# A change to a kernel

A Trainium2 kernel in Tile. Each change is traced through the code before it is run; then its result is given, and at the end why.

## The inputs

From the reference program:

~~~python
kernel_name = 'mk_flamingo_gated_d2_seqx_r4_f7d096'
~~~

The reference program's inputs, by name, type and shape:

~~~text
x: float32 [1, 2048, 256]
ctx_2048: float32 [1, 1601, 512]
mask_BxS2_if0: int32 [1, 1601]
mask_BxS2_ik0: int32 [1, 1601]
g_xattn: float32 [2]
g_ffn: float32 [2]
L0_xattn_W_in: float32 [256, 256]
L0_xattn_b_in: float32 [256]
L0_xattn_g_res: float32 [256]
L0_xattn_g_init: float32 [512]
L0_ffn_router_w: float32 [256, 8]
L0_ffn_router_b: float32 [8]
L0_ffn_w1: float32 [8, 256, 2048]
L0_ffn_w2: float32 [8, 1024, 256]
L1_xattn_b: float32 [1]
L1_ffn_rw1: float32 [256, 1024]
L1_ffn_rb1: float32 [1024]
L1_ffn_rw2: float32 [1024, 8]
L1_ffn_rb2: float32 [8]
L1_ffn_w1: float32 [8, 256, 1024]
L1_ffn_b1: float32 [8, 1024]
L1_ffn_w2: float32 [8, 1024, 256]
L1_ffn_b2: float32 [8, 256]
~~~

## The kernel

This version passes the check below. Parts that the changes do not touch are left out, as marked.

~~~python
import math
from contextlib import ExitStack
import numpy as np
import concourse.bass as bass
import concourse.tile as tile
from concourse import mybir
from concourse.bass import ds
F32 = mybir.dt.float32
F16 = mybir.dt.float16
I32 = mybir.dt.int32
AF = mybir.ActivationFunctionType
ALU = mybir.AluOpType
# ... lines 13 to 16 left out
P = 128
N = 2048
D = 256
NA = N // P
NP = NA // 2
# ... lines 22 to 25 left out
HC = H0 // P
T0 = NA + E - 1
T1 = 2 * NA + E - 1
# ... lines 29 to 32 left out
BL = [(0, 2), (2, 4), (6, 4), (10, 4), (14, 2)]
# ... lines 34 to 39 left out
NW = 14
# ... lines 41 to 47 left out
        self.at = {}
    def add(self, name, w):
        self.at[name] = (self.n, w)
        self.n += w
C32 = Cols()
for _n, _w in (("id", P), ("ti", P), ("on", P), ("L", P), ("seg", 2 * KC), ("s5", 5 * E), ("s9", 9 * E),
               ("pad", 1), ("e8", E), ("thr", NA), ("k", 40), ("dum", 1), ("sel", 4)):
    C32.add(_n, _w)
C16 = Cols()
for _n, _w in (("id", P), ("ti", P), ("ts", P), ("on", P), ("io", P), ("tok", NA), ("tkm", 2 * NA)):
    C16.add(_n, _w)
def constants():
# ... lines 60 to 75 left out
    put(a, C32, "thr", P * np.arange(NA)[None, :])
# ... lines 77 to 84 left out
    put(h, C16, "tok", k + P * np.arange(NA)[None, :])
    put(h, C16, "tkm", k + P * np.array([a0 + i for a0, na in BL for _ in range(2) for i in range(na)])[None, :] - N)
    return {"cst32": a, "cst16": h}
def body(tc, A, out, upto=4):
    nc = tc.nc
    V, S, G, T = nc.vector, nc.scalar, nc.gpsimd, nc.tensor
    with ExitStack() as root:
# ... lines 92 to 114 left out
        lg = const([P, NA, E], F32, "lg")
# ... lines 116 to 122 left out
        X = {}
        def xa(a):
            return X["t"][a // 2][:, a % 2, :]
# ... lines 126 to 149 left out
        def stats(pool, a, dst):
            s6 = pool.tile([P, 6], F32, name="s6", tag="s6", bufs=3)
            V.bn_stats(s6, xa(a))
            V.bn_aggr(dst[:, a, :], s6)
# ... lines 154 to 160 left out
        def split(dst, src, lo):
            if lo == "G":
                S.activation(src, src, AF.Copy, scale=WS)
                S.activation(dst[0], src, AF.Copy)
                G.tensor_sub(dst[1], src, dst[0])
# ... lines 166 to 168 left out
        def first_max(pool, lgv, tag, m, oh):
            n = lgv.shape[1]
            V.tensor_reduce(m, lgv, AX.X, ALU.max)
            q = pool.tile([P, 8, E], F32, name=f"{tag}q", tag=f"{tag}q")[:, 0:n]
            V.tensor_tensor(q, lgv, m[:, :, None].to_broadcast([P, n, E]), ALU.is_ge)
            V.tensor_tensor(q, q, k32("e8")[:, None, :].to_broadcast([P, n, E]), ALU.mult)
            w = pool.tile([P, 8], F32, name=f"{tag}w", tag=f"{tag}w")[:, 0:n]
            V.tensor_reduce(w, q, AX.X, ALU.max)
            V.tensor_tensor(oh.rearrange("p e a -> p a e"), q, w[:, :, None].to_broadcast([P, n, E]), ALU.is_equal)
        class Slots:
            def __init__(self, pool, tmp, psum, sizes, NT, tag):
                self.tmp, self.psum, self.sizes, self.NT, self.tag = tmp, psum, sizes, NT, tag
                self.n = sum(sizes)
                self.first = [sum(sizes[:g]) for g in range(len(sizes))]
                w = self.n + len(sizes)
                buf = pool.tile([P, E * w], F16, name=f"{tag}buf")
                self.buf = [buf[:, E * (c + g):E * (c + g + n + 1)] for g, (c, n) in enumerate(zip(self.first, sizes))]
# ... lines 186 to 195 left out
            def group(self, g):
                n, c0 = self.sizes[g], self.first[g]
# ... lines 198 to 211 left out
                V.tensor_reduce(rk, z.rearrange("p e a -> p a e"), AX.X, ALU.add)
# ... lines 213 to 217 left out
                for c in range(0, n, 4):
                    w = min(4, n - c)
                    V.tensor_tensor(self.ohr[:, c0 + c:c0 + c + w], k16("io")[:, None, :].to_broadcast([P, w, P]), self.tr[:, 1, s + 1 + c:s + 1 + c + w, None].to_broadcast([P, w, P]), ALU.is_equal)
# ... lines 221 to 225 left out
            def tiles(self, scr):
# ... lines 227 to 230 left out
                cmp = self.carve(E, NA)
                V.tensor_tensor(cmp, pt[:, :, None].to_broadcast([P, E, NA]), k32("thr")[:, None, :].to_broadcast([P, E, NA]), ALU.is_gt)
                te = self.carve(E)
                V.tensor_reduce(te, cmp, AX.X, ALU.add)
                self.si = self.carve(E)
                V.tensor_tensor_scan(self.si, k32("on")[:, 0:E], te, 0.0, ALU.mult, ALU.add)
# ... lines 237 to 239 left out
                for g, n in enumerate(self.sizes):
                    s = self.first[g] + g
                    z = self.carve(E, n + 1)
                    V.tensor_tensor(z, self.buf[g].rearrange("p (e a) -> p e a", e=E), se[:, :, None].to_broadcast([P, E, n + 1]), ALU.mult)
                    V.tensor_reduce(self.tf[:, s:s + n + 1], z.rearrange("p e a -> p a e"), AX.X, ALU.add)
                V.tensor_add(self.tf, self.tf, self.tr[:, 0])
            def oht(self, dst, g):
                n, s = self.sizes[g], self.first[g] + g + 1
                V.tensor_tensor(dst, k16("io")[:, None, 0:self.NT].to_broadcast([P, n, self.NT]), self.tf[:, s:s + n, None].to_broadcast([P, n, self.NT]), ALU.is_equal)
            def experts(self, keep):
                NT = self.NT
                ce = self.carve(NT, E)
                V.tensor_tensor(ce, k32("k")[:, 0:NT, None].to_broadcast([P, NT, E]), self.si[:, None, :].to_broadcast([P, NT, E]), ALU.is_ge)
                cf = self.carve(NT)
                V.tensor_reduce(cf, ce, AX.X, ALU.add)
                ek = keep.tile([P, NT], I32, name=f"{self.tag}ek")
                V.tensor_scalar(ek, cf, float(E - 1), None, ALU.min)
                return ek
            def places(self, keep):
                out_ = keep.tile([P, self.n], I32, name=f"{self.tag}posc")
                pf = self.carve(self.n)
                for g, n in enumerate(self.sizes):
                    s, c = self.first[g] + g + 1, self.first[g]
# ... lines 263 to 269 left out
        def slot_weights(slots, keep, pwf, oht, o3, scale, tag):
# ... lines 271 to 275 left out
            for c0, m in o3:
                for z in range(2):
                    G.tensor_tensor(m[:, :, z, :], oht(c0, m.shape[1]), p16[:, z, c0:c0 + m.shape[1], None].to_broadcast([P, m.shape[1], NT]), ALU.mult)
# ... lines 279 to 282 left out
            ws = keep.tile([P, NT], F32, name=f"{tag}ws")
# ... lines 284 to 289 left out
                return self.pool.tile([P, 512], F32, name=name, tag="stg", bufs=self.bufs)
# ... lines 291 to 313 left out
        def stage1(keep, wA):
            with ExitStack() as st:
                sp = Staging(st.enter_context(tc.tile_pool(name="w0s1", bufs=1)), 12)
                w1p = st.enter_context(tc.tile_pool(name="s1", bufs=1))
                w2p = st.enter_context(tc.tile_pool(name="s1b", bufs=2))
                w3p = st.enter_context(tc.tile_pool(name="s1c", bufs=3))
                ps2 = st.enter_context(tc.tile_pool(name="s1p", bufs=2, space=PSUM))
                ps1 = st.enter_context(tc.tile_pool(name="s1q", bufs=1, space=PSUM))
                cx = w1p.tile([P, NW, 2 * D], F32, name="cx")
# ... lines 323 to 331 left out
                def load(shape, src, name):
                    t = w1p.tile(shape, F32, name=name)
                    nc.sync.dma_start(t, src)
                    return t
                wu = w1p.tile([P, 512], F16, name="wu")
# ... lines 337 to 339 left out
                G.memset(mrow, 0)
# ... lines 341 to 345 left out
                bin_ = load([P, D], A["L0_xattn_b_in"].partition_broadcast(P), "bin_")
                def load_x(j0, j1):
                    for j in range(j0, j1):
                        nc.sync.dma_start(X["t"][j], rows2(A["x"][0], j))
# ... lines 350 to 353 left out
                G.memset(cx[96:P, NW - 1, :], 0.0)
# ... lines 355 to 360 left out
                load_x(2, NP)
# ... lines 362 to 365 left out
                gb = w1p.tile([P, D], F32, name="gb")
                G.tensor_scalar(gb, gin, tg[:, 0:1], BCO, ALU.mult, ALU.mult)
                G.tensor_scalar(bin_, bin_, tg[:, 0:1], None, ALU.mult)
                def weave(*threads):
                    threads = [list(t) for t in threads]
                    while any(threads):
                        for t in threads:
                            if t:
                                t.pop(0)()
                def run_all(*threads):
                    for t in threads:
                        for f in t:
                            f()
                def inv_sqrt(v, s1, s2, n, tag, out_, scale=None):
                    w, s, r, q = (w2p.tile([P, n], F32, name=f"{tag}{c}", tag=f"{tag}{c}") for c in "wsrq")
                    def first():
                        V.tensor_scalar(w, v(), s1, s2, ALU.mult, ALU.add)
                        S.activation(s, w, AF.Sqrt)
                    todo = [first, lambda: V.reciprocal(r, s), lambda: V.tensor_mul(q, w, r), lambda: V.tensor_mul(q, q, r),
                            lambda: V.tensor_scalar(q, q, -0.5, 1.5, ALU.mult, ALU.add)]
                    if scale is None:
                        return todo + [lambda: V.tensor_mul(out_, r, q)]
                    return todo + [lambda: V.scalar_tensor_tensor(out_, r, scale, q, ALU.mult, ALU.mult)]
# ... lines 389 to 396 stand in the diff
                def ctx_gain(g, h):
                    cv = cx[:, GR[g][0] + 2 * h:GR[g][0] + 2 * h + 2, 0:D]
                    G.tensor_tensor(cv, cv, gb[:, None, :].to_broadcast([P, 2, D]), ALU.mult)
                def ctx_norm(g):
                    g0, g1 = GR[g][0], GR[g][1] if g < 2 else NW
                    m = g1 - g0
                    ri = w2p.tile([P, m], F32, name="ri", tag=f"ri{m}")
                    def fill(f):
                        n = GR[f][1] - GR[f][0]
                        Ls[f] = w2p.tile([P, 4, P], F32, name="Ls", tag="Ls")
                        dts[f] = w2p.tile([P, 4, D], F32, name="dt", tag="dt", bufs=3)
                        V.tensor_tensor(Ls[f][:, 0:n], k32("L")[:, None, :].to_broadcast([P, n, P]), ri[:, GR[f][0] - g0:GR[f][1] - g0, None].to_broadcast([P, n, P]), ALU.mult)
                    return inv_sqrt(lambda: ss[:, g0:g1], 1.0 / (2 * D), EPS, m, f"c{m}", ri) + [lambda f=f: fill(f) for f in range(g, g + 1 if g < 2 else 4)]
                pds = {}
                def ctx_mm(g, h):
                    pd = pds[g, h] = ps2.tile([P, 2, D], F32, name="pd", tag="pd")
                    for i in range(2):
                        T.matmul(pd[:, i, :], Ls[g][:, 2 * h + i, :], cx[:, GR[g][0] + 2 * h + i, 0:D], start=True, stop=True)
                def ctx_out(g, h):
                    g0, g1 = GR[g]
                    dt_ = dts[g]
                    done = S.activation(dt_[:, 2 * h:2 * h + 2, :], pds.pop((g, h)), AF.Copy)
                    if 2 * h + 2 < g1 - g0:
                        return done
                    i0, i1 = g0, g1
# ... lines 422 to 424 left out
                    if g1 == NW:
# ... lines 426 to 429 left out
                wt = w1p.tile([P, 2, D], F32, name="wt")
                wg = w1p.tile([P, 2, D], F32, name="wg")
                ws_ = w1p.tile([P, 2], F32, name="ws_")
# ... lines 433 to 438 left out
                proj = [lambda: V.tensor_tensor(wg, wn, gr[:, None, :].to_broadcast([P, 2, D]), ALU.mult),
                        lambda: V.tensor_reduce(ws_, wg, AX.X, ALU.add),
# ... lines 441 to 444 left out
                plug = w1p.tile([P, NA], I32, name="plug")
                def plugs():
                    def tile_(shape, dt, name):
                        return w1p.tile(shape, dt, name=name)
# ... lines 449 to 452 left out
                    bf, ohh, ohl = tile_([P, 2, KC], F16, "bf"), tile_([P, KC, NA], F16, "ohh"), tile_([P, KC, P], F16, "ohl")
                    bd, bs, be, pl = tile_([P, NA], F16, "bd"), tile_([P, NA], F32, "bs"), tile_([P, NA], F16, "be"), tile_([P, NA], F32, "pl")
# ... lines 455 to 465 left out
                    def rows(c):
                        w = min(4, KC - c)
                        V.tensor_tensor(ohl[:, c:c + w], k16("io")[:, None, :].to_broadcast([P, w, P]), bf[:, 1, c:c + w, None].to_broadcast([P, w, P]), ALU.is_equal)
                    def place():
                        p = M["t"] = misc("pct")
                        for c in range(KC):
                            T.matmul(p[:, 0:NA], ohl[:, c, :], ohh[:, c, :], start=(c == 0), stop=(c == KC - 1))
                    def cumulate():
                        V.tensor_sub(be, bs, bd)
                        p = M["u"] = misc("pcu")
                        T.matmul(p[:, 0:NA], k16("ti"), bd, start=True, stop=False)
                        T.matmul(p[:, 0:NA], k16("on"), be, start=False, stop=True)
                    return [turn,
# ... lines 479 to 493 left out
                            lambda: V.tensor_tensor(ohh, k16("io")[:, None, 0:NA].to_broadcast([P, KC, NA]), bf[:, 0, :, None].to_broadcast([P, KC, NA]), ALU.is_equal),
                            lambda: rows(0), lambda: rows(4), lambda: rows(8), lambda: rows(12), place,
                            lambda: V.tensor_scalar(bd, M["t"][:, 0:NA], 1.0, None, ALU.min),
                            lambda: V.tensor_tensor_scan(bs, k32("on")[:, 0:NA], bd, 0.0, ALU.mult, ALU.add),
                            cumulate,
                            lambda: V.tensor_scalar(pl, M["u"][:, 0:NA], -1.0, 0.0, ALU.add, ALU.max),
                            lambda: V.tensor_scalar(plug, pl, float(NK - 1), None, ALU.min)]
                rwc = w1p.tile([P, 2, 32], F32, name="rwc")
                def router_weights():
                    prs = ps1.tile([P, 512], F32, name="prs", tag="misc")
                    for k in range(2):
                        T.matmul(prs[:, 0:E], k32("on"), rw[:, k, :], start=(k == 0), stop=(k == 1))
                    rws = w1p.tile([P, E], F32, name="rws")
                    V.memset(rwc, 0.0)
                    V.tensor_scalar(rws, prs[:, 0:E], 1.0 / D, None, ALU.mult)
                    V.tensor_tensor(rwc[:, :, 0:E], rw, rws[:, None, :].to_broadcast([P, 2, E]), ALU.subtract)
                mv = w1p.tile([P, NA, 2], F32, name="mv")
                mv2 = w1p.tile([P, NA, 2], F32, name="mv2")
                rg = w1p.tile([P, NA], F32, name="rg")
                def transposed(j, tag):
                    pt = ps2.tile([P, 2, 2, P], F32, name="pt", tag="pt")
                    for a in range(2):
                        for k in range(2):
                            T.transpose(pt[:, a, k, :], X["t"][j][:, a, P * k:P * k + P], ident)
                    xt = w2p.tile([P, 2, 2, P], F32, name=tag, tag="xt", bufs=4)
                    S.activation(xt, pt, AF.Copy)
# ... lines 520 to 526 stand in the diff
                    xts[j] = transposed(j, "xt1")
                def x_mm(j):
                    ph = phs[j] = ps2.tile([P, 2, D], F32, name="ph", tag="ph")
                    for b in range(2):
                        for k in range(2):
                            T.matmul(ph[:, b, :], xts[j][:, b, k, :], wt[:, k, :], start=(k == 0), stop=(k == 1))
                def x_add(j):
                    for b in range(2):
                        a = 2 * j + b
                        done = V.scalar_tensor_tensor(xa(a), phs[j][:, b, :], rg[:, a:a + 1], xa(a), ALU.mult, ALU.add)
                    return done
                slots = Slots(w1p, w2p, lambda name: ps1.tile([P, 512], F32, name=name, tag="misc"), G0, CAP0, "r0")
                m0 = w1p.tile([P, NA], F32, name="m0")
                r2 = w1p.tile([P, NA], F32, name="r2")
                plts = {}
                def gather(a):
                    G.indirect_dma_start(out=xa(a), out_offset=None, in_=dep[:, :], in_offset=bass.IndirectOffsetOnAxis(ap=plug[:, a:a + 1], axis=0), compute_op=ALU.add)
                def l_turn(j):
                    xts[j] = transposed(j, "xt2")
                def l_stats(a):
                    stats(w3p, a, mv2)
                def l_mm(g):
                    n, j0 = G0[g], slots.first[g] // 2
# ... lines 550 to 558 left out
                def l_gain(g):
                    a0, a1 = slots.first[g], slots.first[g] + G0[g]
                    return inv_sqrt(lambda: mv2[:, a0:a1, 1], 1.0, EPS, a1 - a0, f"l2{g}", r2[:, a0:a1])
                def l_pick(g):
                    a0, n = slots.first[g], G0[g]
                    lv = lg[:, a0:a0 + n, :]
                    V.tensor_tensor(lv.rearrange("p (q b) e -> p b q e", b=2), plts[g].rearrange("p b (q e) -> p b q e", e=32)[:, :, :, 0:E], r2[:, a0:a0 + n].rearrange("p (q b) -> p b q", b=2)[:, :, :, None].to_broadcast([P, 2, n // 2, E]), ALU.mult)
                    V.tensor_tensor(lv, lv, rb[:, None, :].to_broadcast([P, n, E]), ALU.add)
                    pick0(slots, g, m0)
                def l_out(g):
                    a0, n = slots.first[g], G0[g]
                    nb = w2p.tile([P, 8], F32, name="nb", tag="nb")[:, 0:n]
                    V.scalar_tensor_tensor(nb, mv2[:, a0:a0 + n, 0], -1.0, r2[:, a0:a0 + n], ALU.mult, ALU.mult)
                    for j in range(a0 // 2, (a0 + n) // 2):
                        xn = w2p.tile([P, 2, D], F32, name="xn2", tag="xn", bufs=3)
                        for b in range(2):
                            a = 2 * j + b
                            S.activation(xn[:, b, :], xa(a), AF.Identity, scale=r2[:, a:a + 1], bias=nb[:, a - a0:a - a0 + 1])
                        stored.append(nc.sync.dma_start(rows2(xn_d, j), xn))
# ... lines 578 to 585 left out
                        ctx_mm(g, h)
                        ctx_out(g, h)
                def squares(i0, i1):
                    for i in range(i0, i1):
                        ctx_square(i)
                def wl(n):
                    for _ in range(n):
                        if wloads:
                            wloads.pop(0)()
                def sp_(n=1):
                    for _ in range(n):
                        if splits:
                            splits.pop(0)()
                            wl(1)
                plug_ = plugs()
                pwu = ps1.tile([P, 512], F32, name="pwu", tag="plt")
                EN = mybir.EngineType
                with tc.manual_schedule(engines={EN.DVE, EN.Activation, EN.PE, EN.Pool, EN.SP}):
# ... lines 604 to 612 stand in the diff
                    dummies(DUM[1])
                    run_all(plug_[5:9])
                    squares(0, 2)
                    ctx_gain(0, 0)
                    run_all(xg_[1:])
                    squares(2, 4)
                    ctx_gain(0, 1)
                    run_all(proj[0:5])
                    c0 = ctx_norm(0)
                    c0[0]()
                    dummies(DUM[2])
                    proj[5]()
                    weave(c0[1:], plug_[9:13])
                    squares(4, 6)
                    ctx_gain(1, 0)
                    squares(6, 8)
                    ctx_gain(1, 1)
                    x_mm(0)
                    ctx_mm(0, 0)
                    ctx_mm(0, 1)
                    run_all(plug_[13:16])
                    c1 = ctx_norm(1)
                    c1[0]()
                    run_all(plug_[16:18])
                    run_all(c1[1:])
                    squares(8, 10)
                    ctx_gain(2, 0)
                    squares(10, 12)
                    ctx_gain(2, 1)
                    ctx_out(0, 0)
                    ctx_out(0, 1)
                    squares(12, 14)
                    ctx_gain(3, 0)
# ... lines 646 to 715 stand in the diff
            return Q0, stored, rt
        def finish():
            for j in range(NP):
# ... lines 719 to 724 stand in the diff
            first_max(slots.tmp, lg[:, a], "a0", m[:, a], slots.one_hot(g))
            slots.group(g)
        def route0(slots, pool, keep, m, gen):
            n, NT = NA, slots.NT
            slots.tiles(pool.tile([P, 1024], F32, name="scr0"))
            oht = pool.tile([P, n, NT], F16, name="oht0")
            o2 = pool.tile([P, n, NT], F16, name="o20")
            px = slots.psum("px")
            for g, c0 in enumerate(slots.first):
                cs = slice(c0, c0 + G0[g])
                slots.oht(oht[:, cs], g)
                V.tensor_tensor(o2[:, cs], oht[:, cs], k16("tok")[:, cs, None].to_broadcast([P, G0[g], NT]), ALU.mult)
                for c in range(c0, c0 + G0[g]):
                    T.matmul(px[:, 0:NT], slots.ohr[:, c, :], o2[:, c, :], start=(c == 0), stop=(c == n - 1))
            idx = keep.tile([P, NT], I32, name="idx")
            routed = V.tensor_copy(idx, px[:, 0:NT])
            with tc.issue_after(routed.ins):
                ek = slots.experts(keep)
            if not gen:
                overflow(slots.si, NT)
            dl = pool.tile([P, n, E], F32, name="dl")
            sc = pool.tile([P, n], F32, name="sc0")
            with tc.issue_after(routed.ins):
                V.tensor_tensor(dl, lg, m[:, :, None].to_broadcast([P, n, E]), ALU.subtract)
                S.activation(dl, dl, AF.Exp)
                V.tensor_reduce(sc, dl, AX.X, ALU.add)
                V.reciprocal(sc, sc)
                V.tensor_scalar(sc, sc, tg[:, 2:3], PS, ALU.mult, ALU.mult)
            o3 = pool.tile([P, n, 2, NT], F16, name="o30")
            wsl = slot_weights(slots, keep, sc, lambda c, k: oht[:, c:c + k], [(0, o3)], 1.0 / (PS * WS), "w0")
            return idx, ek, wsl, slots.places(keep), routed
        def moe0(l0, rt, wA, wB, sp, W0, NT, tag, extra, stored):
            mp = l0.enter_context(tc.tile_pool(name="m0" + tag, bufs=1))
            m2 = l0.enter_context(tc.tile_pool(name="m0b" + tag, bufs=2))
            U = {}
            idx, ek, wsl, posc, routed = rt
# ... lines 761 to 763 left out
            def quarter(q):
                wq.append(Quarter(q, wA, wB, sp))
                todo.extend(lambda e=e: wq[q].unit(e, "VG"[e % 2]) for e in range(E))
            todo, kt = [], []
            wq = [W0] if W0 else []
            if not W0:
                quarter(0)
                while todo:
                    todo.pop(0)()
            def fetch(k):
                evs[k] = nc.values_load(ek[0:1, k:k + 1], engines=[PE], min_val=0, max_val=E - 1)
                xg = m2.tile([P, D], F32, name="xg", tag="xg", bufs=3)
                G.indirect_dma_start(out=xg, out_offset=None, in_=xn_d[:, :], in_offset=bass.IndirectOffsetOnAxis(ap=idx[:, k:k + 1], axis=0))
# ... lines 777 to 782 left out
                xs.append(t)
                ya.append(mp.tile([P, D], F32, name=f"ya{k}"))
# ... lines 785 to 817 left out
            for i in range(len(items) + 2):
                if i < len(items):
# ... lines 820 to 824 left out
                    if k == 2 and q == NQ - 1:
                        U["u1"] = [load_u1(wA, sp, 0, "w1t", todo, True), None]
                        U["u2"] = [[load_u2(wA, sp, 0, 0, "w2t", todo), None], [None, None]]
                        todo[:] = [f for pair in zip(todo[:E], todo[E:]) for f in pair]
                    for _ in range(1 if q < NQ - 1 and k % 2 else 2 if q == NQ - 1 else 0):
                        if todo and k > 2:
                            with tc.issue_after(routed.ins):
                                todo.pop(0)()
                    if (q, k) == (1, 3) and not tag:
                        with tc.issue_after(stored.ins):
                            for j in range(NP):
                                nc.sync.dma_start(rows2(x1_d, j), X["t"][j])
# ... lines 837 to 845 left out
            assert not todo
            for a in range(NA):
                G.indirect_dma_start(out=xa(a), out_offset=None, in_=y_d[0:NT * P, :], in_offset=bass.IndirectOffsetOnAxis(ap=posc[:, a:a + 1], axis=0), compute_op=ALU.add)
            return U
        def load_u1(pool, sp, hh, tag, todo, mix=False):
# ... lines 851 to 856 left out
            todo += [lambda e=e: unit(e) for e in range(E)]
            return t
        def load_u2(pool, sp, hh, r, tag, todo, lo="V"):
# ... lines 860 to 864 left out
            todo += [lambda e=e: unit(e) for e in range(E)]
            return t
        def keys_prep(xp):
            KT = xp.tile([P, NH, KT_ * P], F16, name="KT")
            Vt = xp.tile([P, KT_, D], F32, name="Vt")
            def emit(pa, m2, sp):
# ... lines 871 to 885 left out
                def one_hot():
                    koh = [sp("koh").bitcast(F16).rearrange("p (c t) -> p c t", t=P) for _ in range(2)]
                    for c in range(0, KC, 4):
                        w = min(4, KC - c)
                        V.tensor_tensor(koh[c // 8][:, c % 8:c % 8 + w], k16("io")[:, None, :].to_broadcast([P, w, P]), H["kf"][:, 1, c:c + w, None].to_broadcast([P, w, P]), ALU.is_equal)
                    ksl = t1([P, KC, 2, KT_], F16, "ksl")
                    for z in range(2):
                        V.tensor_tensor(ksl[:, :, z, :], k16("io")[:, None, 0:KT_].to_broadcast([P, KC, KT_]), H["kf"][:, 0, :, None].to_broadcast([P, KC, KT_]), ALU.is_equal)
                    V.tensor_tensor(ksl[:, :, 0, :], ksl[:, :, 0, :], k16("tok")[:, 0:KC, None].to_broadcast([P, KC, KT_]), ALU.mult)
# ... lines 895 to 915 left out
                def fill(k):
                    kg = sp("kg")
                    G.indirect_dma_start(out=kg, out_offset=None, in_=A["ctx_2048"][0], in_offset=bass.IndirectOffsetOnAxis(ap=H["kidx"][:, k:k + 1], axis=0))
                    kc = sp("kc").bitcast(F16).rearrange("p (h c d) -> p h c d", c=4, d=HD)
                    kv = kg[:, 0:D].rearrange("p (h d) -> p h d", d=HD)
                    G.tensor_copy(kc[:, :, 0, :], kv)
                    G.tensor_sub(kc[:, :, 1, :], kv, kc[:, :, 0, :])
                    G.tensor_copy(kc[:, :, 2, :], kc[:, :, 0, :])
                    G.memset(kc[:, :, 3, :], 0.0)
                    G.memset(kc[:, :, 3, 0:2], 1.0)
                    G.tensor_copy(kc[:, :, 3, 2:4], H["b16"][:, None, :, k].to_broadcast([P, NH, 2]))
                    G.tensor_copy(Vt[:, k, :], kg[:, D:])
# ... lines 928 to 933 left out
                todo = [slots, one_hot, index]
                for k in range(KT_):
                    todo += [lambda k=k: fill(k), lambda k=k: turn(k, 0), lambda k=k: turn(k, 4)]
                return todo
            return KT, Vt, emit
        def attend_packed(ctx, KT, Vt, R, idle):
            kp = ctx.enter_context(tc.tile_pool(name="a1", bufs=1))
# ... lines 941 to 946 left out
            for i in range(4):
# ... lines 948 to 950 left out
                m32s.append(t)
            mv3 = kp.tile([P, NA, 2], F32, name="mv3")
            QTs = {}
            def queries(qb):
                todo = []
                a0, na = BL[qb]
# ... lines 957 to 959 left out
                def head():
                    for a in range(a0, a0 + na):
                        stats(k2, a, mv3)
                    r = rsqrt_v(k2, mv3[:, a0:a0 + na, 1], EPS, na, "l3")
                    V.tensor_scalar(r, r, HD ** -0.5, None, ALU.mult)
                    nb = k2.tile([P, na], F32, name="nb3", tag="nb3")
                    V.scalar_tensor_tensor(nb, mv3[:, a0:a0 + na, 0], -1.0, r, ALU.mult, ALU.mult)
                    hold["r"], hold["nb"] = r, nb
                def prep(i):
                    a = a0 + i
                    lo = V if qb < 2 else G
                    q32 = k2.tile([P, NH, HD], F32, name="q32", tag="q32")
                    r, nb = hold["r"][:, i:i + 1], hold["nb"][:, i:i + 1]
                    lo.tensor_scalar(q32.rearrange("p h d -> p (h d)"), xa(a), r, nb, ALU.mult, ALU.add)
                    qc = k2.tile([P, NH, 3, HD], F16, name="qc", tag="qc")
                    S.activation(qc[:, :, 0:2, :], xa(a).rearrange("p (h d) -> p h d", d=HD)[:, :, None, :].to_broadcast([P, NH, 2, HD]), AF.Identity, scale=r, bias=nb)
# ... lines 976 to 982 left out
                def maxima(i, h):
                    sa = pA.tile([P, 512], F32, name="sa", tag="A")
                    T.matmul(sa, QT[0:96, h, P * i:P * i + P], KT[0:96, h, :], start=True, stop=True)
                    V.tensor_reduce(hold[i][:, h:h + 1], sa, AX.X, ALU.max, negate=True)
# ... lines 987 to 993 left out
                todo.append(head)
                for i in range(na):
                    todo.append(lambda i=i: prep(i))
                for g in range(2):
                    for i in range(na):
                        for h in range(4 * g, 4 * g + 4):
                            todo.append(lambda i=i, h=h: maxima(i, h))
                        todo.append(lambda i=i, g=g: turn(i, g))
                return todo
# ... lines 1003 to 1008 left out
            def score(qb, g, k):
                QT, n = QTs[qb], P * BL[qb][1]
                for t in range(2):
# ... lines 1012 to 1017 left out
                    if k == 1:
                        ps = k2.tile([P, 2, QB], F32, name="ps", tag="ps")[:, :, 0:n]
                        G.tensor_add(ps, pes[qb, g, 0, t], pe)
                        sums[qb, g, t] = ps
                    elif k > 1:
                        ps = sums[qb, g, t]
                        G.tensor_add(ps, ps, pe)
            def weigh(qb, g, k):
# ... lines 1026 to 1032 left out
                if k == KT_ - 1:
                    ot = k2.tile([P, QB], F32, name="ot", tag="ot")[:, 0:n]
                    S.activation(ot, pos_.pop((qb, g)), AF.Copy)
                    late.append((qb, g, ot))
            def wind_up(qb, g, ot):
                a0, na = BL[qb]
# ... lines 1039 to 1041 left out
                    T.matmul(pl[HD * j:HD * (j + 1), :], k32("on")[:, 0:HD], sums[qb, g, j // 2][:, j % 2, :], start=True, stop=True, tile_position=(0, HD * j))
# ... lines 1043 to 1053 left out
                on = k2.tile([P, 4, 4, HD], F32, name="on", tag="on", bufs=1)[:, 0:na]
                V.tensor_tensor(on, qo.rearrange("p i (j d) -> p i j d", d=HD), rl.rearrange("p (i j) -> p i j", j=4)[:, :, :, None].to_broadcast([P, na, 4, HD]), ALU.mult)
                for i in range(na // 2):
                    xv = X["t"][a0 // 2 + i][:, :, P * g:P * g + P]
# ... lines 1058 to 1079 left out
        def attend_any(ctx):
            gp = ctx.enter_context(tc.tile_pool(name="g1", bufs=1))
            g2 = ctx.enter_context(tc.tile_pool(name="g2", bufs=2))
# ... lines 1083 to 1094 left out
            for c in range(KC):
                n = min(P, NK - P * c)
                kg = g2.tile([P, 2 * D], F32, name="kgg", tag="kgg")
# ... lines 1098 to 1105 left out
            mvg = gp.tile([P, NA, 2], F32, name="mvg")
            for a in range(NA):
                stats(g2, a, mvg)
            r = rsqrt_v(gp, mvg[:, :, 1], EPS, NA, "lg")
            V.tensor_scalar(r, r, HD ** -0.5, None, ALU.mult)
            for a in range(NA):
                q32 = g2.tile([P, D], F32, name="qg", tag="qg")
                V.tensor_scalar(q32, xa(a), mvg[:, a, 0:1], r[:, a:a + 1], ALU.subtract, ALU.mult)
# ... lines 1114 to 1116 left out
                qT = g2.tile([P, 2, P], F32, name="qT", tag="qT")
                V.tensor_copy(qT, pt)
                og = g2.tile([P, D], F32, name="og", tag="og")
                for h in range(NH):
# ... lines 1121 to 1125 left out
                    L = g2.tile([P, NKP], F32, name="Lg", tag="Lg")
                    V.scalar_tensor_tensor(L, sc_.rearrange("p a b -> p (a b)")[:, 0:NKP], kany, am, ALU.mult, ALU.add)
                    nm = g2.tile([P, 1], F32, name="nm", tag="nm")
                    V.tensor_reduce(nm, L, AX.X, ALU.max, negate=True)
                    ls = g2.tile([P, 1], F32, name="ls", tag="ls")
                    S.activation(L, L, AF.Exp, bias=nm, accum_out=ls)
                    V.reciprocal(ls, ls)
                    PT_ = g2.tile([P, KC, P], F32, name="PTg", tag="PTg", bufs=1)
# ... lines 1134 to 1143 left out
                V.scalar_tensor_tensor(xa(a), og, tg[:, 1:2], xa(a), ALU.mult, ALU.add)
        class Router:
            def __init__(self, ctx, keep, NT, tag):
                rp = ctx.enter_context(tc.tile_pool(name="b1" + tag, bufs=1))
# ... lines 1148 to 1150 left out
                self.lg1 = rp.tile([P, NA, E], F32, name="lg1")
                self.g1 = rp.tile([P, 2, 2, H0], F16, name="g1")
                self.g2 = rp.tile([P, HC, 32], F32, name="g2")
# ... lines 1154 to 1156 left out
                self.mv4 = rp.tile([P, NA, 2], F32, name="mv4")
                self.NT, self.tag = NT, tag
                self.slots = Slots(rp, self.r2, lambda name: self.pT.tile([P, 512], F32, name=name, tag="T"), [2 * na for _, na in BL], NT, "r1" + tag)
                self.pw = rp.tile([P, 2 * NA], F32, name="pw")
            def setup(self):
                r2 = self.r2
                g1, g2, br = self.g1, self.g2, self.br
                def first():
                    G.memset(g2, 0.0)
                    G.memset(self.ones, 1.0)
                    nc.sync.dma_start(g2[:, :, 0:E], A["L1_ffn_rw2"].rearrange("(c p) e -> p c e", p=P))
                    V.tensor_scalar(g2, g2, 0.5 / WS, None, ALU.mult)
                    nc.sync.dma_start(self.rb2, A["L1_ffn_rb2"].partition_broadcast(P))
                    b32 = self.scratch("b32")[0:33]
                    G.memset(b32, 0.0)
                    for r in (0, 32):
                        nc.sync.dma_start(b32[r:r + 1, :], A["L1_ffn_rb1"][None, :])
                    V.tensor_scalar(br, b32, WS, None, ALU.mult)
                    V.scalar_tensor_tensor(br[32:33], b32[32:33], WS, br[32:33], ALU.mult, ALU.subtract)
                    zr = self.scratch("zr")[:, 0:D]
                    G.memset(zr, 0.0)
                    nc.sync.dma_start(xm_d[N:N + P, :], zr)
                    nc.sync.dma_start(acc[N:N + P, :], zr)
                def part(k):
                    s = self.scratch("g1s")
                    nc.sync.dma_start(s, A["L1_ffn_rw1"][P * k:P * (k + 1), :])
                    for c in range(0, H0, 512):
                        split([g1[:, w, k, c:c + 512] for w in range(2)], s[:, c:c + 512], "G")
                return [first, lambda: part(0), lambda: part(1)]
            def block(self, qb):
                r2, pT, pA, mv4 = self.r2, self.pT, self.pA, self.mv4
                a0, na = BL[qb]
                n = P * na
                asl = slice(a0, a0 + na)
                H = {}
                def head():
                    for a in range(a0, a0 + na):
                        stats(r2, a, mv4)
# ... lines 1195 to 1198 left out
                    for jj in range(na // 2):
                        nc.sync.dma_start(rows2(acc, a0 // 2 + jj), X["t"][a0 // 2 + jj])
                def prep(jj):
                    j = a0 // 2 + jj
                    xn = r2.tile([P, 2, D], F32, name="xn4", tag="xn4")
                    for b in range(2):
                        i = 2 * jj + b
                        S.activation(xn[:, b, :], xa(2 * j + b), AF.Identity, scale=H["r"][:, i:i + 1], bias=H["nb"][:, i:i + 1])
# ... lines 1207 to 1216 left out
                def chunk(c):
                    xT = H["xT"]
                    ph = pA.tile([P, QB], F32, name="ph", tag="A")[:, 0:n]
                    T.matmul(ph, self.br[:, P * c:P * c + P], self.ones[:, 0:n], start=True, stop=False)
                    mm3(ph, [[self.g1[:, w, k, P * c:P * c + P] for k in range(2)] for w in range(2)], [[xT[:, x, k, 0:n] for k in range(2)] for x in range(2)], start=False)
# ... lines 1222 to 1226 left out
                def batch(b):
                    pg = pT.tile([P, QB], F32, name="pg", tag="T")[:, 0:n]
                    for q in range(4):
                        c = 4 * b + q
                        T.matmul(pg[32 * q:32 * q + 32, :], self.g2[:, c, :], H[c], start=True, stop=True, tile_position=(0, 32 * q))
# ... lines 1232 to 1236 left out
                def last():
# ... lines 1238 to 1241 left out
                    V.tensor_reduce(lr, pt.rearrange("p i (q e) -> p i e q", q=4)[:, :, 0:E, :], AX.X, ALU.add)
                    V.tensor_tensor(self.lg1[:, asl, :], lr, self.rb2[:, None, :].to_broadcast([P, na, E]), ALU.add)
                todo = [head] + [lambda jj=jj: prep(jj) for jj in range(na // 2)]
                for c in range(HC):
                    todo.append(lambda c=c: chunk(c))
                    if c == 4:
                        todo.append(lambda: batch(0))
# ... lines 1249 to 1257 left out
                def weight():
                    pw = self.pw[:, 2 * a0:2 * (a0 + na)]
# ... lines 1260 to 1266 left out
                todo += [lambda: batch(1), last, pick, lambda: self.slots.group(qb), weight]
                return todo
            def finish(self, keep):
# ... lines 1270 to 1274 left out
                for g0, g1 in parts:
                    c0 = slots.first[g0]
                    k = sum(slots.sizes[g0:g1])
                    m = self.scratch("oh2").bitcast(F16)[:, 0:k * 2 * NT].rearrange("p (c z k) -> p c z k", z=2, k=NT)
                    ohp.append((c0, m))
                    for g in range(g0, g1):
                        n, c = slots.sizes[g], slots.first[g]
                        v = m[:, c - c0:c - c0 + n]
                        slots.oht(v[:, :, 1, :], g)
                        V.tensor_tensor(v[:, :, 0, :], v[:, :, 1, :], k16("tkm")[:, c:c + n, None].to_broadcast([P, n, NT]), ALU.mult)
# ... lines 1285 to 1291 left out
                idx = keep.tile([P, NT], I32, name="idx1")
                routed = V.tensor_tensor(idx, xf, px[:, 0:NT], ALU.add)
                ek = slots.experts(keep)
# ... lines 1295 to 1297 left out
                wsl = slot_weights(slots, keep, self.pw, lambda c, k: dict(ohp)[c][:, :, 1, :], o3, 1.0 / PS, "w1")
                wsw = keep.tile([P, NT], F32, name="wsw")
                V.tensor_scalar(wsw, wsl, 1.0 / WS, None, ALU.mult)
                return idx, ek, wsl, wsw, routed
        def moe1(st, rt, U, wA, NT, tag):
            wC = st.enter_context(tc.tile_pool(name="wC" + tag, bufs=1))
            idx, ek, wsl, wsw, routed = rt
            mp = st.enter_context(tc.tile_pool(name="m1" + tag, bufs=1))
# ... lines 1306 to 1310 left out
            def fetch(k, hh):
# ... lines 1312 to 1319 left out
                if hh == 0:
                    xg = m2.tile([P, D], F32, name="xg", tag="xg", bufs=2 if tag else 3)
                    G.indirect_dma_start(out=xg, out_offset=None, in_=xm_d[:, :], in_offset=bass.IndirectOffsetOnAxis(ap=idx[:, k:k + 1], axis=0))
# ... lines 1323 to 1346 left out
            def down(k, hh):
# ... lines 1348 to 1357 left out
                G.indirect_dma_start(out=acc[:, :], out_offset=bass.IndirectOffsetOnAxis(ap=idx[:, k:k + 1], axis=0), in_=yb, in_offset=None, compute_op=ALU.add)
            items = [(k, hh) for hh in range(2) for k in range(NT)]
            todo = []
            fetch(0, 0)
            for i in range(len(items) + 2):
                if i < len(items):
# ... lines 1364 to 1366 left out
                    if i == 2:
                        u1[1] = load_u1(wC, sp, 1, "u11", todo)
                        u2[1] = [load_u2(wC, sp, 1, r, "u21", todo) for r in range(2)]
                    if 2 <= i and todo:
                        with tc.issue_after(routed.ins):
                            todo.pop(0)()
# ... lines 1373 to 1377 left out
        def run(gen):
            tag = "g" if gen else ""
            with ExitStack() as base:
                keep = base.enter_context(tc.tile_pool(name="keep" + tag, bufs=1))
                wA = base.enter_context(tc.tile_pool(name="wA" + tag, bufs=1))
                with ExitStack() as mid:
                    xp = mid.enter_context(tc.tile_pool(name="xp" + tag, bufs=1))
                    X["t"] = [xp.tile([P, 2, D], F32, name=f"x{j}") for j in range(NP)]
                    W0 = KT = Vt = emit = stored = None
                    if gen:
                        for j in range(NP):
                            nc.sync.dma_start(X["t"][j], rows2(x1_d, j))
                        with ExitStack() as rs:
                            rp = rs.enter_context(tc.tile_pool(name="rt0", bufs=1))
                            pps = rs.enter_context(tc.tile_pool(name="rt0p", bufs=2, space=PSUM))
                            slots = Slots(rp, rp, lambda name: pps.tile([P, 512], F32, name=name, tag="rt"), G0, T0, "q0")
                            m0 = rp.tile([P, NA], F32, name="m0")
                            for g in range(len(G0)):
                                pick0(slots, g, m0)
                            rt = route0(slots, rp, keep, m0, True)
                    else:
                        W0, stored, rt = stage1(keep, wA)
                        V.tensor_scalar(kany, ktot, 0.5, None, ALU.is_gt)
                        kfew = keep.tile([1, 1], F32, name="kfew")
# ... lines 1402 to 1408 left out
                    with ExitStack() as l0:
                        wB = l0.enter_context(tc.tile_pool(name="wB" + tag, bufs=1))
                        sp = Staging(l0.enter_context(tc.tile_pool(name="w0s" + tag, bufs=1)), 6)
                        U = moe0(l0, rt, wA, wB, sp, W0, T0 if gen else CAP0, tag, emit, stored)
                    if upto == 2:
                        return finish()
                    with ExitStack() as ax:
# ... lines 1416 to 1419 left out
                        R = Router(ax, keep, T1 if gen else CAP1, tag)
                        if gen:
# ... lines 1422 to 1425 left out
                            todo = []
                            U["u2"][0][1] = load_u2(wA, sp, 0, 1, "w2t", todo)
                            for f in todo:
# ... lines 1429 to 1432 left out
                        else:
                            idle = R.setup()
                            U["u2"][0][1] = load_u2(wA, sp, 0, 1, "w2t", idle, "G")
                            attend_packed(ax, KT, Vt, R, idle)
                        rt = R.finish(keep)
                    if upto == 3:
                        return finish()
                moe1(base, rt, U, wA, T1 if gen else CAP1, tag)
# ... lines 1441 to 1469 left out
~~~

## The check

Each version is built for the chip and then run in the instruction-level simulator with its race detector on. The run must end, and the outputs must be finite and agree with the reference within bounds. A version can fail by a data race, a semaphore race, a deadlock, NaN or inf, wrong values, a read of memory that it has not written, or a refusal by the build. The simulator fills memory that was never written with NaN and refuses most reads of bytes that still belong to an earlier tile. Tile gives a tile its slot at its first write; tiles of one tag take their slots in the order in which the code first writes them, while other ready work may be reordered; a deadlock over slots is found when the kernel is built.

## Change 1, to the kernel above

~~~diff
--- before.py
+++ after.py
@@ -389,8 +389,8 @@
                 ss = w1p.tile([P, NW], F32, name="ss")
                 GR = [(0, 4), (4, 8), (8, 12), (12, NW)]
                 Ls, dts = {}, {}
-                def add_bias(j):
-                    G.tensor_tensor(X["t"][j], X["t"][j], bin_[:, None, :].to_broadcast([P, 2, D]), ALU.add)
+                def add_bias(j, eng=G):
+                    eng.tensor_tensor(X["t"][j], X["t"][j], bin_[:, None, :].to_broadcast([P, 2, D]), ALU.add)
                 def ctx_square(i):
                     jk = w2p.tile([P, 2 * D], F16, name="jk", tag="jk")
                     S.activation(jk, cx[:, i, :], AF.Square, accum_out=ss[:, i:i + 1])
@@ -520,7 +520,16 @@
                     return xt
                 xts, phs = {}, {}
                 def x_stats(a0, a1):
-                    return [lambda a=a: stats(w3p, a, mv) for a in range(a0, a1)]
+                    todo, s6 = [], {}
+                    def first(a):
+                        s6[a] = w3p.tile([P, 6], F32, name="s6", tag="s6")
+                        V.bn_stats(s6[a], xa(a))
+                    for a in range(a0, a1 + 1):
+                        if a < a1:
+                            todo.append(lambda a=a: first(a))
+                        if a > a0:
+                            todo.append(lambda a=a: V.bn_aggr(mv[:, a - 1, :], s6[a - 1]))
+                    return todo
                 def x_gain(a0, a1):
                     return inv_sqrt(lambda: mv[:, a0:a1, 1], 1.0 + EPS, EPS * EPS, a1 - a0, "l1", rg[:, a0:a1], tg[:, 0:1])
                 def x_turn(j):
@@ -604,9 +613,9 @@
                     dummies(DUM[0])
                     run_all(plug_[0:4])
                     xs_ = x_stats(0, 4)
-                    run_all(xs_[0:2])
+                    run_all(xs_[0:3])
                     x_turn(0)
-                    run_all(plug_[4:5], xs_[2:4])
+                    run_all(plug_[4:5], xs_[3:])
                     x_turn(1)
                     xg_ = x_gain(0, 4)
                     xg_[0]()
@@ -646,70 +655,81 @@
                     x_mm(1)
                     ctx_mm(1, 0)
                     ctx_mm(1, 1)
-                    run_all(plug_[18:21])
+                    run_all(plug_[18:21], x_stats(4, 6))
                     c2 = ctx_norm(2)
                     c2[0]()
                     x_add(0)
                     ctx_out(1, 0)
-                    weave(c2[1:])
+                    run_all(c2[1:])
                     x_turn(2)
                     ctx_out(1, 1)
+                    plug_[21]()
                     dummies(DUM[3])
                     wl(WL[0])
                     ctx(2)
                     ctx(3)
                     wl(12 - WL[0])
                     x_add(1)
-                    run_all(plug_[21:])
-                    run_all(x_stats(4, 8))
-                    run_all(x_gain(4, 8))
+                    add_bias(0)
+                    add_bias(1)
+                    run_all(plug_[22:24], x_stats(6, 8))
                     x_turn(3)
-                    for j in range(4):
-                        add_bias(j)
                     x_mm(2)
+                    g1 = x_gain(4, 8)
+                    weave(g1, plug_[24:])
+                    add_bias(2)
+                    add_bias(3)
                     x_mm(3)
+                    x_turn(4)
+                    for a in range(4):
+                        gather(a)
                     run_all(x_stats(8, 12))
-                    x_turn(4)
                     x_turn(5)
-                    x_add(2)
-                    run_all(x_gain(8, 12))
-                    add_bias(4)
-                    add_bias(5)
+                    g2 = x_gain(8, 12)
+                    g2[0]()
                     x_mm(4)
-                    x_add(3)
-                    run_all(x_stats(12, 16))
-                    run_all(x_gain(12, 16))
+                    weave(g2[1:], x_stats(12, 16))
                     x_turn(6)
                     x_turn(7)
-                    add_bias(6)
-                    add_bias(7)
                     x_mm(5)
+                    g3 = x_gain(12, 16)
+                    g3[0]()
+                    x_add(2)
+                    gather(4)
+                    gather(5)
+                    run_all(g3[1:])
+                    sp_(1)
+                    x_add(3)
+                    gather(6)
+                    gather(7)
+                    x_mm(6)
+                    router_weights()
+                    for j in range(4, NP):
+                        add_bias(j, V)
                     x_add(4)
-                    sp_()
-                    x_mm(6)
-                    x_add(5)
-                    sp_()
+                    gather(8)
+                    gather(9)
                     x_mm(7)
-                    x_add(6)
-                    sp_()
-                    x_add(7)
-                    router_weights()
-                    for a in range(NA):
-                        gather(a)
-                    sp_()
                     g = 0
                     for a in range(NA):
                         l_stats(a)
                         if a % 2:
                             l_turn(a // 2)
+                        if a in (1, 3, 5):
+                            j = 5 + a // 2
+                            x_add(j)
+                            gather(2 * j)
+                            gather(2 * j + 1)
                         if a in (7, 11, 15):
                             run_all(l_gain(g))
                             l_mm(g)
                             l_pick(g)
                             g += 1
-                        sp_()
+                        if a in SPA:
+                            sp_()
+                rt = route0(slots, w1p, keep, m0, False)
+                with tc.issue_after(rt[4].ins):
                     sp_(24)
-                rt = route0(slots, w1p, keep, m0, False)
                 for g in range(len(G0)):
                     l_out(g)
                 stored = stored[-1]
@@ -719,6 +739,7 @@
                 nc.sync.dma_start(rows2(acc, j), X["t"][j])
         G0 = (8, 4, 4)
         WL = (6,)
+        SPA = (0, 2, 4, 6, 8, 9, 10, 11, 12, 13, 14)
         DUM = (30, 10, 24, 6)
         def pick0(slots, g, m):
             a = slice(slots.first[g], slots.first[g] + G0[g])
~~~

### Trace

1. Diff, in order.
   - `add_bias` gains `eng=G`. It writes `X["t"][j]` and reads `bin_`.
   - `x_stats` becomes a skewed list of `bn_stats`/`bn_aggr` on tag `s6` in `w3p`, with no explicit `bufs`.
   - The slices become `xs_[0:3]` and `xs_[3:]`.
   - The scheduled tail is reordered: `x_mm`/`x_add` (PSUM tag `ph`), `x_turn` (tags `pt`, `xt`), `x_gain` (tags `l1*`), `plug_`, `gather`, `router_weights` (PSUM tag `misc`), `add_bias(j, V)` and `sp_`.
   - `route0` now precedes `sp_(24)`, which sits under `issue_after(rt[4].ins)`.
   - `SPA` is a new constant.

2. `x_stats(0, 4)` by hand gives first0; first1, aggr0; first2, aggr1; first3, aggr2; aggr3, which is 8 items. `xs_[0:3]` runs first0, first1, aggr0 and `xs_[3:]` runs the other five. Does tag `s6` run out? `w3p` has `bufs=3` and at most two `s6` tiles are live, so each new `bn_stats` finds a slot whose `bn_aggr` was already written. `l_stats` uses the same tag with `bufs=3`. This closes.

3. Is `add_bias` on Vector legal? All three operands are F32 in SBUF from partition 0, with broadcast only on a free dimension. Is raw `x` still what `x_turn` and `x_stats` see? Biases 0 and 1 follow `xs_`, `x_turn(0)` and `x_turn(1)`. Biases 2 and 3 follow `x_stats(6, 8)` and `x_turn(3)`. Biases 4 to 7 follow `x_stats(12, 16)` and `x_turn(7)`. The mean and variance come from the same values as before. Adding bias before `x_add` for j = 2 to 7 is also the old order. Nothing is wrong here.

4. Gather coverage: 0..3, then 4,5 after `x_add(2)`, 6,7 after `x_add(3)`, and 8,9 after `x_add(4)`. In the loop, a = 1, 3, 5 gives j = 5, 6, 7 and gathers 10 to 15. `l_stats(10)` comes at a = 10, after its gather at a = 1, and `l_stats(14)` follows the gather at a = 5. Each block is gathered once and each `x_add` runs once. `plug` is written by the last item of `plug_`, inside `weave(g1, plug_[24:])`, before `gather(0)`. The pieces `[18:21]`, `[21]`, `[22:24]`, `[24:]` tile the list. The writer of `dep` is in left-out lines, but `ctx(3)` still stands before the gathers.

5. Tag `xt` has 4 slots. `x_turn(4)` takes xt0 (read by `x_mm(0)`), `x_turn(7)` takes xt3 (read by `x_mm(3)`), and `l_turn(0..3)` take those of `x_mm(4..7)`. All of those reads are written earlier in the code. `x_mm(7)` also precedes `l_turn(0)`, so `xts[j]` is not overwritten too soon.

6. Tag `ph`: `ps2` is `tile_pool(name="s1p", bufs=2, space=PSUM)`, and `ps2.tile([P, 2, D], F32, name="ph", tag="ph")` is 2048 bytes per partition, one bank. So there are two slots. The old code always wrote `x_add(j)` before `x_mm(j+2)`. New trips:
   - ph2 takes ph0's slot after `x_add(0)`, and ph3 takes ph1's after `x_add(1)`.
   - ph4 (`x_mm(4)`) needs ph2's slot, but `x_add(2)` is written later.

   Does this already lock? The block is `tc.manual_schedule(engines={EN.DVE, EN.Activation, EN.PE, EN.Pool, EN.SP})`, so the written order per engine is taken as the queue order. PE stands at `x_mm(4)`. DVE must reach `x_add(2)` through `g2[1:]`, the stats for 12..15 and the Vector half of `g3[0]`. The reciprocal in `g2[1:]` needs the Sqrt of `g2[0]`, which ACT holds before the copy of `x_turn(6)`. None of this waits on PE work behind `x_mm(4)`. DVE gets there, ph2 is freed and PE moves on.

7. ph5 (`x_mm(5)`) needs `x_add(3)`. On DVE that follows `g3[1:]` and one split. The Sqrt of `g3[0]` sits on ACT behind the copies of `x_turn(6)` and `x_turn(7)`, whose transposes precede `x_mm(5)` on PE. That chain also drains, as far as the printed lines show; the split body is partly left out.

8. ph6 (`x_mm(6)`) needs ph4's slot, which is released by `x_add(4)`. The code reads `x_mm(6)`, `router_weights()`, `add_bias(4..7, V)`, `x_add(4)`. What lies between on DVE? `router_weights` has `T.matmul(prs[:, 0:E], k32("on"), rw[:, k, :], ...)` on PE, written after `x_mm(6)`. Then comes `V.tensor_scalar(rws, prs[:, 0:E], 1.0 / D, ...)` on DVE, written before `x_add(4)`. The chain is:
   - PE: `x_mm(6)` waits for ph4's release, that is, for `x_add(4)` on DVE.
   - DVE: `x_add(4)` stands behind `tensor_scalar(rws, prs)`, which waits for the `prs` matmuls.
   - PE: the `prs` matmuls stand behind `x_mm(6)`.

   This is a closed cycle of three waits. Could the `ph` slot be free by another route? The other slot holds ph5, whose reader `x_add(5)` is later still, at a = 1 of the loop. Could the matmul pass ahead? PE's own window pulls only weight loads ahead; the Trainium skill, on TensorE, says matmuls themselves start and complete in program order. Only a scheduler free to reorder PE or DVE inside the manual block could break the cycle, and both engines are named in it.

9. Remaining places. ph7 (`x_mm(7)`) waits for `x_add(5)`, and DVE has `l_stats(0)`, `l_stats(1)` before it with no need of later PE work. `misc` has one slot, and `prs` takes it after `pl` has read `pcu`. The `l1*` tags have two slots and each gain list ends before the one after next. `rt[4]` is `routed`, which already has `.ins`. `SPA` is assigned in `body` before `run` calls `stage1`.

10. Weighing. Statistics, gathers, bias order and names all close. The one finding is step 8: `x_mm(6)` on PE, the `rws` read of `prs` on DVE, and `x_add(4)` behind it wait on one another. It depends on neither timing nor data, given written order on PE and DVE. The forecast is a deadlock over the `ph` slots, most likely found while the kernel is built. The residual doubt is whether the manual block lets the router matmuls go before `x_mm(6)`.

Verdict before the run: it deadlocks (chance of passing: 17 in 100).

### Result

The version deadlocked.

~~~text
DeadlockException: Deadlock detected!
Tile s1_715 (needed by I-716, InstDMACopy from kernel.py::303) is waiting for a slot of tag 'stg' of pool 'w0s1' (bufs=12); all of that tag's slots are held by s1_480, s1_484, s1_486, s1_505, s1_507, s1_511, s1_513, s1_671, s2_482, s2_488, s2_509, s2_515.
Tile ph_681 (needed by I-682, InstMatmult from kernel.py::541) is waiting for a slot of tag 'ph' (without tag= or offset=, a tile's tag is its name) of pool 's1p' (bufs=2); all of that tag's slots are held by ph_609, ph_645.
If the tiles on a line above must be live at the same time, raise bufs= for their tag or give some of them another tag.
  line 1487, in kernel: with tile.TileContext(nc, schedule_with_timeline_sim=True) as tc:
~~~

## Trying a fix

Step 8 found this fault. `ph_681` is the tile of `x_mm(6)`; `ph_609` and `ph_645` are those of `x_mm(4)` and `x_mm(5)`. The `stg` line is likely a follower: `s1_715` waits behind splits stuck on the same queues. The router matmuls must precede `x_mm(6)` on PE.

~~~diff
--- before.py
+++ after.py
@@ -703,6 +703,6 @@
                     gather(6)
                     gather(7)
+                    router_weights()
                     x_mm(6)
-                    router_weights()
                     for j in range(4, NP):
                         add_bias(j, V)
~~~

PE now runs the `prs` matmuls before it waits for `x_add(4)`, so DVE passes `rws`, reaches `x_add(4)` and frees a `ph` slot. The `misc` slot is free once `pl` has read `pcu`. `x_mm(7)` still waits for `x_add(5)`, before which the printed DVE work needs nothing queued behind it on PE. The remaining risk is the `stg` line: the split bodies and the loads are partly left out, and a second cycle or race could show there. Chance of passing: 80 in 100.

The patched version passed the check.

The pass confirms that the swap cures the fault, and that the `stg` line needed no repair of its own; the patched version was not run on a chip. It gives up only `x_mm(6)` ahead of the two router matmuls on PE. The cause's "must precede `x_mm(6)`" is too strong: by the printed lines, `router_weights()` after `x_add(4)` would also open the cycle, untried. Which splits held `stg` was a reading of left-out lines.

## Why change 1 failed

The rule is read from the code and fits the runs: inside `tc.manual_schedule` each named engine keeps its written order, and a tile that reuses a PSUM slot waits for the last reader of the slot's earlier tile. A reader must therefore not stand, on its own engine, behind work that needs a matmul written after the waiting one. The earlier kernel wrote `x_add(4)` before `x_mm(6)`, and `router_weights()` after `x_add(7)`.

On a chip. The build stops while the instructions are being ordered, so no program exists and nothing reaches a chip.

The trace in hindsight. The forecast was right, and by the real cause: step 8 decided it and holds.

Steps 6 and 7 let `x_mm(4)` and `x_mm(5)` drain; the patched version, which keeps both orders and passed, supports that. Step 7 rested partly on the left-out split body. Step 9 names only `l_stats(0)` and `l_stats(1)` ahead of `x_add(5)` and leaves out the `sp_()` at a = 0, which `SPA` puts between them and whose body is partly left out; the pass shows that it closes no cycle. The residual doubt of step 10, that the manual block might let the router matmuls pass `x_mm(6)`, is settled: they did not. The trace never looked at tag `stg`, which the message also lists. No second fault showed.

To carry over. When matmuls and their readers are reordered under a manual schedule, check for each matmul that reuses a PSUM slot whether anything written ahead of the slot's freeing reader, on that reader's engine, needs PE work written after the matmul.
